# A change to a kernel

A Trainium2 kernel in raw Bass. Each change is traced through the code before it is run; then its result is given, and at the end why.

## The inputs

From the reference program:

~~~python
kernel_name = 'mk_xattn_seq_d2_seqx_r2_c85a3e'
~~~

The reference program's inputs, by name, type and shape:

~~~text
x: float32 [4, 2048, 512]
ctx_1024: float32 [4, 154, 512]
mask_BxS2_bf1: bool [4, 154]
L0_xattn_Wq: float32 [512, 512]
L0_xattn_Wk: float32 [512, 512]
L0_xattn_Wv: float32 [512, 512]
L0_xattn_Wo: float32 [512, 512]
L0_xattn_g_q: float32 [512]
L0_xattn_g_c: float32 [512]
L0_xattn_g_out: float32 [512]
L1_xattn_W_q: float32 [512, 128]
L1_xattn_W_k: float32 [512, 128]
L1_xattn_W_v: float32 [512, 128]
L1_xattn_W_o: float32 [128, 512]
L1_xattn_w1: float32 [512, 512]
L1_xattn_b1: float32 [512]
L1_xattn_w2: float32 [512, 512]
L1_xattn_b2: float32 [512]
~~~

## The kernel

This version passes the check below. Parts that the changes do not touch are left out, as marked.

~~~python
from contextlib import ExitStack
import concourse.bass as bass
from concourse import mybir
F32 = mybir.dt.float32
F16 = mybir.dt.float16
U8 = mybir.dt.uint8
ALU = mybir.AluOpType
ACT = mybir.ActivationFunctionType
AX = mybir.AxisListType
P = 128
D = 512
C = D // P
B, S, SK = 4, 2048, 154
# ... lines 14 to 17 left out
T = 512
SUB = T // P
NT = B * S // T
TPB = S // T
H0, D0 = 16, 32
H1, D1 = 8, 16
G0 = H0 // 4
G1 = H1 // 4
EPS = 1e-6
WS = 64.0
# ... lines 28 to 32 left out
class Steps:
    def __init__(self, names):
        self.names = names.split() if isinstance(names, str) else list(names)
        assert len(set(self.names)) == len(self.names)
        self.at = {n: i + 1 for i, n in enumerate(self.names)}
    def upto(self, turn, name):
        return turn * len(self.names) + self.at[name]
def nums(fmt, n):
    return [fmt.format(i) for i in range(n)]
def order_qm():
    return ["q0", "q1"] + [n for m in range(2, G0) for n in nums("m{}", 8 * m - 8)[8 * m - 16:] + [f"q{m}"]] \
        + nums("m{}", 32)[16:]
def order_scores():
    names = ["r0"] + nums("s0{}", 4)
    for g in range(G0 - 1):
        n = g + 1
        names += [f"r{n}", f"s{n}0", f"s{n}1", f"w{g}", f"s{n}2", f"s{n}3", f"v{g}"]
    return names + [f"w{G0 - 1}", f"v{G0 - 1}"]
PRE_ACT = Steps("sq sqr kst0")
PRE_POOL = Steps("r")
# ... lines 53 to 61 stand in the diff
ACT_A = Steps([n for g in range(G0) for n in [f"er{g}"] + nums(f"e{g}" + "{}", 4)]
              + ["dsb"] + nums("oh{}", G0) + nums("sqy{}", SUB)
# ... lines 64 to 75 stand in the diff
POOL_B = Steps(nums("xb{}", C))
# ... lines 77 to 83 stand in the diff
            **{f"r{g}": ("act", f"er{g}") for g in range(G0)}, "dt": ("dve", "dd"),
# ... lines 85 to 97 stand in the diff
    same = [u for u, bank in ring if bank == dict(ring)[unit]]
    k = same.index(unit)
    return (same[k - 1], 0) if k else (same[-1], 1)
def bank_f(unit):
    return dict(RING_F)[unit]
def bank_a(unit):
    return dict(RING_A)[unit]
def bank_b(unit):
    return dict(RING_B)[unit]
def static_first(t):
    return isinstance(t, int) and t == 0
def early(t):
    return isinstance(t, int) and t < 2
def static_last(t):
# ... lines 112 to 118 stand in the diff
            return stack.enter_context(nc.sbuf_tensor(name, shape, dt))
        def sem(name):
            return stack.enter_context(nc.semaphore(name))
        WQ, WO, W1, W2 = (sb(n, [P, 2, C, D], F16) for n in ("WQ", "WO", "W1", "W2"))
        WQ1 = sb("WQ1", [P, 2, C, P], F16)
        WO1 = sb("WO1", [P, 2, 1, D], F16)
        ident = sb("ident", [P, P])
        gout_b = sb("gout_b", [P, D])
        gq_c, gc_c, b1_c, b2_c = (sb(n, [P, C]) for n in ("gq_c", "gc_c", "b1_c", "b2_c"))
        one = sb("one", [P, 1])
# ... lines 129 to 135 left out
        V0r = img0[:, o:o + K0_VR].bitcast(F32).rearrange("p (m k) -> p m k", m=G0); o += K0_VR
# ... lines 137 to 139 left out
        K1st = img1[:, o:o + K1_ST].rearrange("p (h k) -> p h k", h=H1); o += K1_ST
        K1blk = img1[:, o:o + K1_BLK]; o += K1_BLK
        V1 = img1[:, o:o + K1_V].bitcast(F32).rearrange("p (h k) -> p h k", h=H1); o += K1_V
# ... lines 143 to 149 stand in the diff
        Qst = sb("Qst", [P, H0, T], F16)
        Pr = sb("Pr", [P, 10, T])
        Ou = ybuf
# ... lines 153 to 159 stand in the diff
        junk_y = sb("junk_y", [P, 2, D], F16)
        ss, r1, ssy, ry = (sb(n, [P, SUB]) for n in ("ss", "r1", "ssy", "ry"))
        ms, msy = sb("ms", [P, SUB]), sb("msy", [P, SUB])
        XT = sb("XT", [P, C, T])
        XS = sb("XS", [P, 2, C, T], F16)
        Q1s = sb("Q1s", [P, 2, T], F16)
        Q1st = sb("Q1st", [P, 4, T], F16)
        OD = sb("OD", [P, G1, T])
        rq1 = sb("rq1", [P, G1, SUB, 4])
# ... lines 169 to 175 stand in the diff
        mrow_u8 = sb("mrow_u8", [P, SK], U8)
        mcol_u8, mrem_u8, mval_u8 = (sb(n, [P, 1], U8) for n in ("mcol_u8", "mrem_u8", "mval_u8"))
        mcol, mrem = sb("mcol", [P, 1]), sb("mrem", [P, 1])
        quad, par, sel, valid = sb("quad", [P, 4]), sb("par", [P, 2]), sb("sel", [P, H1]), sb("valid", [P, 1])
        junk2 = sb("junk2", [P, D], F16)
# ... lines 181 to 198 left out
        psum = [stack.enter_context(nc.psum_tensor(f"bank{i}", [P, T], F32)) for i in range(8)]
        ring_f, ring_a, ring_b, bank_o, bank_d = psum[0:2], psum[2:4], psum[4:6], psum[6], psum[7]
        image0 = nc.dram_tensor("image0", [B * P, IMG0 // 2], F32, kind="Internal").ap()
        image1 = nc.dram_tensor("image1", [B * P, IMG1 // 2], F32, kind="Internal").ap()
        const_ready, weights_in, vec_in = sem("const_ready"), sem("weights_in"), sem("vec_in")
        stage_in = [sem(f"stage_in{i}") for i in range(6)]
        weight_hi, weight_split, weight_g = sem("weight_hi"), sem("weight_split"), sem("weight_g")
        pre_zero = sem("pre_zero")
        pre_act, pre_pool, pre_pe, pre_dve = (sem(n) for n in ("pre_act", "pre_pool", "pre_pe", "pre_dve"))
        ctx_in, image_out, images_free = sem("ctx_in"), sem("image_out"), sem("images_free")
        pre_tmp, pre_tmp2, pre_kt = sem("pre_tmp"), sem("pre_tmp2"), sem("pre_kt")
        N_ZERO = 9 + 6 + 1 + 4 * G1 + 2
# ... lines 211 to 216 stand in the diff
        N_STACK = 12 * 16
        block = stack.enter_context(nc.Block())
        BIG = [(wk, gc_c, lambda q, c: WKV[:, 0, q, c, :]), (wv, gc_c, lambda q, c: WKV[:, 1, q, c, :]),
               (wq, gq_c, lambda q, c: WQ[:, q, c, :]), (wo, None, lambda q, c: WO[:, q, c, :]),
               (w1t, None, lambda q, c: W1[:, q, c, :]), (w2t, None, lambda q, c: W2[:, q, c, :])]
        SMALL = [(wk1, lambda q: WKV1[:, 0, q, :, :].rearrange("p c n -> p (c n)")),
                 (wv1, lambda q: WKV1[:, 1, q, :, :].rearrange("p c n -> p (c n)")),
                 (wq1, lambda q: WQ1[:, q, :, :].rearrange("p c n -> p (c n)")),
# ... lines 225 to 229 left out
        def started(e):
            e.wait_ge(image_out, 32 * B)
# ... lines 232 to 235 left out
        def _(sp):
            for v, dst in ((gq, gq_c), (gc, gc_c), (b1, b1_c), (b2, b2_c)):
                sp.dma_start(dst[:, :], v).then_inc(vec_in, 16)
            sp.dma_start(gout_b[:, :], gout.rearrange("(a n) -> a n", a=1).to_broadcast([P, D])).then_inc(vec_in, 16)
# ... lines 240 to 248 left out
            def value(v):
                return v if isinstance(v, int) else sp.to_reg(v)
# ... lines 251 to 290 left out
            def load_image0(a):
                if not static_first(a):
                    sp.wait_ge(pe_a, PE_A.upto(a - 1, "v3"))
                sp.dma_start(img0[:, K0_BLK:].bitcast(F32),
                             image0[bass.ds(batch_of(a) * P, P), K0_BLK // 2:]).then_inc(kv0_in, 16)
            def stack1(b_):
                lo, hi = value(DVE_B.upto(b_, "ql")), value(ACT_B.upto(b_, "qh"))
                if not static_first(b_):
                    used = value(PE_B.upto(b_ - 1, "r1"))
                    sp.wait_ge(pe_b, used)
                sp.wait_ge(dve_b, lo)
                sp.wait_ge(act_b, hi)
# ... lines 303 to 306 left out
            def stack0(f):
                hi, lo = value(ACT_F.upto(f, "qh3")), value(DVE_F.upto(f, "ql3"))
                if not static_first(f):
                    used = value(PE_A.upto(f - 1, "r3"))
                    sp.wait_ge(pe_a, used)
                sp.wait_ge(act_f, hi)
                sp.wait_ge(dve_f, lo)
                for piece, part in enumerate((0, 0, 1)):
                    for j in range(4):
                        sp.dma_start(Qst[32 * piece:32 * piece + 32, j::4, :],
# ... lines 317 to 329 stand in the diff
                    read = value(DVE_A.upto(f - 1, "y3"))
                    sp.wait_ge(dve_a, read)
                sp.wait_ge(x_in, arrived)
# ... lines 333 to 344 stand in the diff
                if "a" in new:
                    load_image0(a)
# ... lines 347 to 351 left out
                    stack_max1(b_)
                if f is not None:
# ... lines 354 to 359 stand in the diff
                    for n in range(3):
                        store(b_, n)
                if f is not None:
                    stack_max0(f)
# ... lines 364 to 369 stand in the diff
            with sp.Fori(0, (NT - 4) // TPB) as k:
                for n in range(TPB):
# ... lines 372 to 374 left out
            step(NT - 1, NT - 2, NT - 3, None)
            step(None, NT - 1, NT - 2, None)
            step(None, None, NT - 1, None)
            for k in range(2):
                sp.wait_ge(out_done[k], 2 * 16 * NT)
        @block.gpsimd
        def _(pool):
            pool.memset(ident[:, :], 0.0).then_inc(const_ready, 1)
# ... lines 383 to 386 left out
            pool.memset(one[:, :], 1.0).then_inc(const_ready, 1)
# ... lines 388 to 391 left out
            pool.affine_select(out=sel[:, :], in_=sel[:, :], compare_op=ALU.is_gt, fill=1.0, base=0,
                               pattern=[[D1, H1]], channel_multiplier=-1).then_inc(const_ready, 1)
# ... lines 394 to 396 left out
            pool.affine_select(out=sel[:, :], in_=sel[:, :], compare_op=ALU.is_gt, fill=0.0, base=D1,
                               pattern=[[D1, H1]], channel_multiplier=-1).then_inc(const_ready, 1)
# ... lines 399 to 401 left out
            with pool.Fori(0, B) as b:
                pool.wait_ge(pre_dve, PRE_DVE.upto(b, "ms"))
                pool.tensor_tensor(rsc[:, :], msc[:, :], mhalf[:, 0:2], ALU.pow).then_inc(pre_pool, 1)
            started(pool)
# ... lines 406 to 420 stand in the diff
            def add_b2(b_, m):
# ... lines 422 to 430 stand in the diff
                    for n in range(2):
                        norm_y(a, n)
# ... lines 433 to 449 left out
        def _(act):
            act.wait_ge(weights_in, 16 * len(SMALL))
            for i, (_, dst) in enumerate(SMALL):
                act.activation(dst(0), stage_small[:, i, :], ACT.Copy, scale=WS).then_inc(weight_hi, 1)
            act.wait_ge(weight_g, 2)
            def weight_hi_part(i):
                _, g, dst = BIG[i]
                act.wait_ge(stage_in[i], 16)
                for c in range(C):
                    act.activation(dst(0, c), stage[i][:, c, :], ACT.Copy,
                                   scale=WS if g is None else g[:, c:c + 1]).then_inc(weight_hi, 1)
# ... lines 461 to 474 left out
            def norm_x(f, s):
                if s == 0:
                    act.wait_ge(x_in, 16 * f + 16)
                if s >= 2:
# ... lines 479 to 490 stand in the diff
                    act.wait_ge(stack0_in, N_STACK * f)
                act.activation(Qs[:, 0, m, :], ring_f[bank_f(f"q{m}")][:, :], ACT.Copy,
                               scale=QS0).then_inc(act_f, 1)
            def neg_max(f):
# ... lines 495 to 501 stand in the diff
                    act.wait_ge(pe_b, PE_B.upto(a - 2, f"v{g}"))
                act.wait_ge(pe_a, PE_A.upto(a, unit))
                act.activation(Pr[:, 5 * (g % 2) + j, :], ring_a[bank_a(unit)][:, :], ACT.Exp).then_inc(act_a, 1)
            def den(a):
                act.wait_ge(pe_a, PE_A.upto(a, "v3"))
                act.activation(Dsb[:, :], bank_d[:, :], ACT.Copy).then_inc(act_a, 1)
            def o_hi(a, m):
                if m == 0 and not static_first(a):
                    act.wait_ge(pe_a, PE_A.upto(a - 1, "y3"))
                act.wait_ge(dve_a, DVE_A.upto(a, f"on{m}"))
                act.activation(AO[:, 0, m, :], Ou[:, m, :], ACT.Copy).then_inc(act_a, 1)
            def y_sq(a, s):
                act.wait_ge(dve_a, DVE_A.upto(a, f"y{s}"))
                if s >= 2:
                    act.wait_ge(act_a, ACT_A.upto(a, f"sqy{s - 2}"))
# ... lines 517 to 524 stand in the diff
                act.activation(XS[:, 0, :, s * P:(s + 1) * P], src, ACT.Copy).then_inc(act_a, 1)
            def q1_hi(b_):
                act.wait_ge(pe_b, PE_B.upto(b_, "q"))
                if not static_first(b_):
                    act.wait_ge(stack1_in, N_STACK * b_)
                act.activation(Q1s[:, 0, :], ring_b[bank_b("q")][:, :], ACT.Copy, scale=QS1).then_inc(act_b, 1)
            def neg_max1(b_):
# ... lines 532 to 538 stand in the diff
                    act.wait_ge(pe_a, PE_A.upto(b_ + 1, f"v{g + 2}"))
                act.wait_ge(pe_b, PE_B.upto(b_, unit))
                act.activation(Pr[:, 5 * g + j, :], ring_b[bank_b(unit)][:, :], ACT.Exp).then_inc(act_b, 1)
            def od(b_, g):
                act.wait_ge(pe_b, PE_B.upto(b_, f"v{g}"))
                act.activation(OD[:, g, :], bank_o[:, :], ACT.Copy).then_inc(act_b, 1)
            def o1_hi(b_):
                act.wait_ge(pe_b, PE_B.upto(b_, "ot"))
                act.activation(O1s[:, 0, :], ring_b[bank_b("ot")][:, :], ACT.Copy).then_inc(act_b, 1)
            def x_split(b_, m):
                act.wait_ge(dve_b, DVE_B.upto(b_, f"xo{m}"))
                act.activation(XS[:, 0, m, :], XT[:, m, :], ACT.Copy).then_inc(act_b, 1)
            def hidden(b_, f):
                act.wait_ge(pe_b, PE_B.upto(b_, f"h{f}"))
                if f >= 2:
# ... lines 554 to 564 stand in the diff
                        norm_x(f, n)
                if a is not None:
# ... lines 567 to 645 left out
                if f is not None:
                    q_hi(f, 3)
# ... lines 648 to 667 stand in the diff
            for i in range(3, len(BIG)):
                weight_hi_part(i)
# ... lines 670 to 672 left out
            with act.Fori(1, NT - 2) as i:
                step(i + 2, i + 1, i)
            step(None, NT - 1, NT - 2)
            step(None, None, NT - 1)
        @block.vector
        def _(dve):
# ... lines 679 to 713 left out
            with dve.Fori(0, B) as b:
# ... lines 715 to 757 left out
                for layer in range(2):
# ... lines 759 to 780 left out
                    else:
                        dve.wait_ge(pre_pe, PRE_PE.upto(b, "kk"))
                        dve.tensor_scalar(KTs1[:, 0, 0, :], psum[2][:, 0:KA], 1.0 / WS, None, ALU.mult).then_inc(pre_kt, 1)
                        dve.wait_ge(pre_kt, 5 * b + 5)
                        dve.scalar_tensor_tensor(KTs1[:, 1, 0, :], psum[2][:, 0:KA], 1.0 / WS, KTs1[:, 0, 0, :],
                                                 ALU.mult, ALU.subtract).then_inc(pre_dve, 1)
# ... lines 787 to 800 left out
                        dve.tensor_scalar(V1[:, :, 0:D1], psum[6][:, 0:H1 * D1].rearrange("p (h d) -> p h d", h=H1),
                                          1.0 / WS, None, ALU.mult).then_inc(pre_dve, 1)
                        dve.wait_ge(pre_pe, PRE_PE.upto(b, "vr1"))
                        for j in range(4):
                            q = slice(32 * j, 32 * j + 32)
                            ins = dve.tensor_scalar(V1r[q, :, 32 * j:32 * j + D1], psum[7][q, 0:G1 * D1].rearrange(
                                "p (g d) -> p g d", g=G1), 1.0 / WS, None, ALU.mult)
# ... lines 808 to 828 stand in the diff
                    dve.wait_ge(stack0_in, N_STACK * f)
                dve.scalar_tensor_tensor(Qs[:, 1, m, :], ring_f[bank_f(f"q{m}")][:, :], QS0, Qs[:, 0, m, :],
                                         ALU.mult, ALU.subtract).then_inc(dve_f, 1)
            def maxima(f, n):
                m, s, half = n // 8, n % 8 // 2, n % 2
                dve.wait_ge(pe_f, PE_F.upto(f, f"m{n}"))
                dve.tensor_reduce(mx[:, s, 4 * m + 2 * half:4 * m + 2 * half + 2],
                                  ring_f[bank_f(f"m{n}")][:, 0:UNIT].rearrange("p (h k) -> p h k", h=2),
                                  AX.X, ALU.max).then_inc(dve_f, 1)
            def o_evac(a, m):
                if m == 0 and not static_first(a):
                    dve.wait_ge(pe_a, PE_A.upto(a - 1, "x2t3"))
                dve.wait_ge(pe_a, PE_A.upto(a, f"w{m}"))
                dve.tensor_copy(Ou[:, m, :], bank_o[:, :]).then_inc(dve_a, 1)
            def den(a):
                dve.wait_ge(pe_a, PE_A.upto(a, "dt"))
# ... lines 845 to 848 left out
                dve.tensor_copy(dst, main).then_inc(dve_a, 1)
                dve.wait_ge(dve_a, DVE_A.upto(a, "dm"))
                dve.tensor_tensor(rq[:, :, :].rearrange("p s (m j) -> p s m j", m=4), rest, dst, ALU.add).then_inc(dve_a, 1)
                dve.wait_ge(dve_a, DVE_A.upto(a, "dd"))
                dve.tensor_scalar(dq[:, :, :], rq[:, :, :], 1e-30, None, ALU.max).then_inc(dve_a, 1)
                dve.wait_ge(dve_a, DVE_A.upto(a, "dg"))
# ... lines 855 to 887 left out
            def maxima1(b_, n):
                s, j = n // 4, n % 4
                dve.wait_ge(pe_b, PE_B.upto(b_, f"m{n}"))
                dve.tensor_reduce(mx1[:, s, j::4], ring_b[bank_b(f"m{n}")][:, 0:UNIT].rearrange("p (h k) -> p h k", h=2),
                                  AX.X, ALU.max).then_inc(dve_b, 1)
            def o1_norm(b_, g):
                src = ring_b[bank_b(f"od{g}")][:, :].rearrange("p (s j k) -> p s j k", s=SUB, j=4)
                dve.wait_ge(pe_b, PE_B.upto(b_, f"od{g}"))
                dve.reciprocal(rq1[:, g, :, :].unsqueeze(3), src[:, :, :, D1:D1 + 1]).then_inc(dve_b, 1)
                dve.wait_ge(dve_b, DVE_B.upto(b_, f"rc{g}"))
                dst = On1[:, :, 64 * g:64 * g + 64].rearrange("p s (j d) -> p s j d", j=4)
                dve.tensor_tensor(dst, src[:, :, :, 0:D1], rq1[:, g, :, :].unsqueeze(3).to_broadcast([P, SUB, 4, D1]),
                                  ALU.mult).then_inc(dve_b, 1)
            def o1_lo(b_):
                dve.wait_ge(act_b, ACT_B.upto(b_, "oh"))
                dve.tensor_tensor(O1s[:, 1, :], ring_b[bank_b("ot")][:, :], O1s[:, 0, :], ALU.subtract).then_inc(dve_b, 1)
            def residual_x(b_, m):
                dve.wait_ge(pe_b, PE_B.upto(b_, f"xo{m}"))
                dve.scalar_tensor_tensor(XT[:, m, :], ring_b[bank_b(f"xo{m}")][:, :], 1.0 / WS, XT[:, m, :],
                                         ALU.mult, ALU.add).then_inc(dve_b, 1)
            def x_split(b_, m):
                dve.wait_ge(act_b, ACT_B.upto(b_, f"xh{m}"))
                dve.tensor_tensor(XS[:, 1, m, :], XT[:, m, :], XS[:, 0, m, :], ALU.subtract).then_inc(dve_b, 1)
            def hidden(b_, f):
                dve.wait_ge(act_b, ACT_B.upto(b_, f"h{f}"))
                dve.tensor_copy(HS[:, 0, f, :], Ht[:, f % 2, :]).then_inc(dve_b, 1)
                dve.wait_ge(dve_b, DVE_B.upto(b_, f"hh{f}"))
                dve.tensor_tensor(HS[:, 1, f, :], Ht[:, f % 2, :], HS[:, 0, f, :], ALU.subtract).then_inc(dve_b, 1)
# ... lines 916 to 922 stand in the diff
                    q1_lo(b_)
                    for n in range(4):
# ... lines 925 to 940 left out
                if a is not None:
                    o_evac(a, 3)
                    den(a)
# ... lines 944 to 956 stand in the diff
                        o_lo(a, n)
# ... lines 958 to 968 stand in the diff
                    o1_lo(b_)
                if f is not None:
                    for n in range(2, 4):
                        x_lo(f, n)
# ... lines 973 to 1062 left out
        def _(pe):
# ... lines 1064 to 1122 left out
            def free_f(f, unit):
                wait_bank(RING_F, READER_F, {"act": act_f, "dve": dve_f}, {"act": ACT_F, "dve": DVE_F}, f, unit)
                return ring_f[bank_f(unit)]
            def free_a(a, unit):
                wait_bank(RING_A, READER_A, {"act": act_a, "dve": dve_a}, {"act": ACT_A, "dve": DVE_A}, a, unit)
                return ring_a[bank_a(unit)]
# ... lines 1129 to 1144 stand in the diff
                    ins.then_inc(pe_f, 1)
            def max_unit(f, n):
                m, s, half = n // 8, n % 8 // 2, n % 2
                bank = free_f(f, f"m{n}")
                if n % 8 == 0:
                    pe.wait_ge(act_f, ACT_F.upto(f, f"qh{m}"))
                if n == 0:
                    pe.wait_ge(blk0_in, 16 * batch_of(f) + 16)
                pe.matmul(bank[:, 0:UNIT], Qs[:, 0, m, s * P:(s + 1) * P], Kblk[:, m, half * UNIT:(half + 1) * UNIT],
                          start=True, stop=True).then_inc(pe_f, 1)
            def max_transpose(f):
                bank = free_f(f, "mt")
                pe.wait_ge(dve_f, DVE_F.upto(f, "mx31"))
                for s in range(SUB):
                    ins = pe.transpose(bank[0:H0, s * P:(s + 1) * P], mx[:, s, :], ident[:, :])
                ins.then_inc(pe_f, 1)
            def scores(a, g, j):
                if g == 0 and j == 4:
                    pe.wait_ge(stack0_in, N_STACK * (a + 1))
                    pe.wait_ge(max0_in, 16 * a + 16)
# ... lines 1165 to 1174 left out
            def values_rest(a, g):
                if g:
                    pe.wait_ge(dve_a, DVE_A.upto(a, f"o{g - 1}"))
                elif not static_first(a):
                    if not early(a):
                        pe.wait_ge(act_b, ACT_B.upto(a - 2, "od1"))
# ... lines 1181 to 1183 left out
            def values(a, g):
# ... lines 1185 to 1189 left out
                ins.then_inc(pe_a, 1)
            def denominators(a, g):
# ... lines 1192 to 1195 left out
                pe.matmul(bank_d[32 * g:32 * g + 32, :], E0r[:, :], Pr[:, slot + 4, :],
                          start=False, stop=g == G0 - 1, skip_group_check=True).then_inc(pe_a, 1)
            def den_transpose(a):
                bank = free_a(a, "dt")
                pe.wait_ge(act_a, ACT_A.upto(a, "dsb"))
                for s in range(SUB):
                    ins = pe.transpose(bank[:, s * P:(s + 1) * P], Dsb[:, s * P:(s + 1) * P], ident[:, :])
# ... lines 1203 to 1211 stand in the diff
                if s == 0:
                    pe.wait_ge(dve_a, DVE_A.upto(a, f"ol{k}"))
                ins = split_chunk(bank[:, :], lambda p, c: AO[:, p, c, s * P:(s + 1) * P],
                             lambda q, c: WO[:, q, c, :], k, C)
                if k == C - 1:
                    ins.then_inc(pe_a, 1)
            def x2_transpose(a, s):
                bank = free_a(a, f"x2t{s}")
                pe.wait_ge(dve_a, DVE_A.upto(a, f"x2_{s}"))
                for c in range(C):
                    ins = pe.transpose(bank[:, c * P:(c + 1) * P], ybuf[:, s, c * P:(c + 1) * P], ident[:, :])
                ins.then_inc(pe_a, 1)
            def query1(b_, k):
                bank = free_b(b_, "q") if k == 0 else ring_b[bank_b("q")]
                if k == 0:
                    pe.wait_ge(dve_a, DVE_A.upto(b_, "x2l3"))
                ins = split_chunk(bank[:, :], lambda p, c: WQ1[:, p, c, :], lambda q, c: XS[:, q, c, :], k, C)
                if k == C - 1:
                    ins.then_inc(pe_b, 1)
            def max_unit1(b_, n):
                s, j = n // 4, n % 4
                bank = free_b(b_, f"m{n}")
                if n == 0:
                    pe.wait_ge(act_b, ACT_B.upto(b_, "qh"))
# ... lines 1236 to 1278 left out
            def o1_back(b_):
                bank = free_b(b_, "ot")
                pe.wait_ge(dve_b, DVE_B.upto(b_, "on1"))
                for s in range(SUB):
                    ins = pe.transpose(bank[:, s * P:(s + 1) * P], On1[:, s, :], ident[:, :])
                ins.then_inc(pe_b, 1)
            def project_out1(b_, m):
                bank = free_b(b_, f"xo{m}")
                if m == 0:
                    pe.wait_ge(dve_b, DVE_B.upto(b_, "ol"))
                split_matmul(bank[:, :], lambda p, c: WO1[:, p, c, m * P:(m + 1) * P],
                             lambda q, c: O1s[:, q, :], 1).then_inc(pe_b, 1)
            def hidden(b_, f, k):
                bank = free_b(b_, f"h{f}") if k == 0 else ring_b[bank_b(f"h{f}")]
                if f == 0:
                    pe.wait_ge(dve_b, DVE_B.upto(b_, f"xl{k}"))
                ins = split_chunk(bank[:, :], lambda p, c: W1[:, p, c, f * P:(f + 1) * P],
                             lambda q, c: XS[:, q, c, :], k, C)
                if k == C - 1:
                    ins.then_inc(pe_b, 1)
            def ffn_out(b_, m, k):
                bank = free_b(b_, f"f{m}") if k == 0 else ring_b[bank_b(f"f{m}")]
                if m == 0:
                    pe.wait_ge(dve_b, DVE_B.upto(b_, f"hl{k}"))
                ins = split_chunk(bank[:, :], lambda p, c: W2[:, p, c, m * P:(m + 1) * P],
# ... lines 1304 to 1316 stand in the diff
                        query1(b_, n)
                if a is not None:
# ... lines 1319 to 1418 left out
                    den_spread(a, 3)
                if b_ is not None:
# ... lines 1421 to 1434 stand in the diff
                    for n in range(2, 4):
                        project_out(a, 0, n)
                    for n in range(2):
                        project_out(a, 1, n)
                if b_ is not None:
# ... lines 1440 to 1448 stand in the diff
                    for n in range(2):
                        project_out1(b_, n)
# ... lines 1451 to 1582 left out
                    max_unit(f, 24)
                if a is not None:
# ... lines 1585 to 1592 stand in the diff
                    x2_transpose(a, 1)
# ... lines 1594 to 1608 stand in the diff
                    for n in range(30, 32):
                        max_unit(f, n)
# ... lines 1611 to 1619 left out
def kernel(x, ctx_1024, mask_BxS2_bf1, L0_xattn_Wq, L0_xattn_Wk, L0_xattn_Wv, L0_xattn_Wo, L0_xattn_g_q,
           L0_xattn_g_c, L0_xattn_g_out, L1_xattn_W_q, L1_xattn_W_k, L1_xattn_W_v, L1_xattn_W_o, L1_xattn_w1,
           L1_xattn_b1, L1_xattn_w2, L1_xattn_b2):
    import numpy as np
    import concourse.bacc as bacc
    from concourse.bass_utils import run_bass_kernel_spmd
    def by_chunk(v):
# ... lines 1627 to 1633 stand in the diff
        "wq1": L1_xattn_W_q, "wk1": L1_xattn_W_k, "wv1": L1_xattn_W_v, "wo1": L1_xattn_W_o,
        "w1t": np.asarray(L1_xattn_w1).T, "b1": by_chunk(L1_xattn_b1), "w2t": np.asarray(L1_xattn_w2).T, "b2": by_chunk(L1_xattn_b2),
    }
# ... lines 1637 to 1643 stand in the diff
~~~

## The check

Each version is built for the chip and then run in the instruction-level simulator with its race detector on. The run must end, and the outputs must be finite and agree with the reference within bounds. A version can fail by a data race, a semaphore race, a deadlock, NaN or inf, wrong values, a read of memory that it has not written, or a refusal by the build. The simulator fills memory that was never written with NaN and refuses most reads of bytes that still belong to an earlier tile.

## Change 1, to the kernel above

~~~diff
--- before.py
+++ after.py
@@ -53,9 +53,9 @@
 PRE_PE = Steps("ta0 tb0 ta1 tb1 k0 k1 k2 k3 v0 vr0 kk v1 vr1")
 PRE_DVE = Steps("masks ms sc0 cn0 ct0 sum0 mean0 ck0 cks0 ct1 sum1 mean1 ck1 cks1 "
                 "k0_0 k0_1 k0_2 k0_3 kst0 v0 vr0 kk km kst1 v1 vr1")
-PE_F = Steps(nums("xt{}", SUB) + order_qm() + ["mt"])
-ACT_F = Steps(nums("sq{}", SUB) + nums("xh{}", SUB) + nums("qh{}", G0) + ["negm"])
-DVE_F = Steps(["ms"] + nums("xn{}", SUB) + nums("xl{}", SUB)
+PE_F = Steps(["xb"] + order_qm() + ["mt"])
+ACT_F = Steps(nums("sq{}", SUB) + nums("xh{}", C) + nums("qh{}", G0) + ["negm"])
+DVE_F = Steps(["ms"] + nums("xn{}", C) + nums("xl{}", C)
               + ["ql0", "ql1"] + nums("mx{}", 8) + ["ql2"] + nums("mx{}", 16)[8:] + ["ql3"] + nums("mx{}", 32)[16:])
 POOL_F = Steps("r")
 PE_A = Steps(order_scores() + ["dt"] + nums("rb{}", G0) + nums("y{}", SUB) + nums("x2t{}", SUB))
@@ -64,12 +64,12 @@
               + [n for s in range(SUB) for n in (f"xf{s}", f"x2h{s}")])
 DVE_A = Steps(nums("o{}", G0) + ["dm", "dd", "dg", "rc"] + "on0 on1 ol0 on2 ol1 on3 ol2 ol3".split()
               + "y0 y1 ms0 y2 ms1 x2_0 y3 ms2 x2_1 x2l0 ms3 x2_2 x2l1 x2_3 x2l2 x2l3".split())
-POOL_A = Steps(nums("rr{}", G0) + nums("ry{}", SUB))
+POOL_A = Steps(nums("ry{}", SUB))
 PE_B = Steps(["q"] + nums("m{}", 16) + ["mt"]
              + [n for g in range(G1) for n in [f"r{g}"] + nums(f"s{g}" + "{}", 4) + [f"v{g}"]]
-             + ["od0", "od1", "ot"] + nums("xo{}", C) + nums("h{}", C) + nums("f{}", C) + nums("t{}", SUB))
+             + ["od0", "od1", "ot"] + nums("xo{}", C) + nums("h{}", C) + nums("f{}", C))
 ACT_B = Steps(["qh", "negm"] + [n for g in range(G1) for n in [f"er{g}"] + nums(f"e{g}" + "{}", 4) + [f"od{g}"]]
-              + ["oh"] + nums("xh{}", C) + nums("h{}", C) + nums("t{}", SUB))
+              + ["oh"] + nums("xh{}", C) + nums("h{}", C))
 DVE_B = Steps(["ql"] + nums("mx{}", 16) + ["rc0", "on0", "rc1", "on1", "ol"]
               + ["xo0", "xo1", "xl0", "xo2", "xl1", "xo3", "xl2", "xl3"]
               + [n for f in range(C) for n in (f"hh{f}", f"hl{f}")] + nums("f{}", C))
@@ -77,7 +77,7 @@
 def in_turn(units, banks):
     return [(u, banks[i % len(banks)]) for i, u in enumerate(units)]
 RING_F = in_turn(PE_F.names, (0, 1))
-READER_F = {**{f"xt{s}": ("dve", f"xl{s}") for s in range(SUB)}, **{f"q{m}": ("dve", f"ql{m}") for m in range(G0)},
+READER_F = {"xb": ("dve", f"xn{C - 1}"), **{f"q{m}": ("dve", f"ql{m}") for m in range(G0)},
             **{f"m{n}": ("dve", f"mx{n}") for n in range(32)}, "mt": ("act", "negm")}
 RING_A = in_turn([n for n in PE_A.names if n[0] not in "wv"], (0, 1))
 READER_A = {**{f"s{g}{j}": ("act", f"e{g}{j}") for g in range(G0) for j in range(4)},
@@ -85,13 +85,12 @@
             **{f"rb{m}": ("dve", f"on{m}") for m in range(G0)}, **{f"y{s}": ("dve", f"y{s}") for s in range(SUB)},
             **{f"x2t{s}": ("dve", f"x2l{s}") for s in range(SUB)}}
 RING_B = in_turn(["q"] + nums("m{}", 16) + ["mt"] + [n for g in range(G1) for n in [f"r{g}"] + nums(f"s{g}" + "{}", 4)] \
-    + ["od0", "od1", "ot"] + nums("xo{}", C) + nums("h{}", C) + nums("f{}", C) + nums("t{}", SUB), (0, 1))
+    + ["od0", "od1", "ot"] + nums("xo{}", C) + nums("h{}", C) + nums("f{}", C), (0, 1))
 READER_B = {"q": ("dve", "ql"), **{f"m{n}": ("dve", f"mx{n}") for n in range(16)}, "mt": ("act", "negm"),
             **{f"s{g}{j}": ("act", f"e{g}{j}") for g in range(G1) for j in range(4)},
             **{f"r{g}": ("act", f"er{g}") for g in range(G1)}, "od0": ("dve", "on0"), "od1": ("dve", "on1"),
             "ot": ("dve", "ol"), **{f"xo{m}": ("dve", f"xo{m}") for m in range(C)},
-            **{f"h{f}": ("act", f"h{f}") for f in range(C)}, **{f"f{m}": ("dve", f"f{m}") for m in range(C)},
-            **{f"t{s}": ("act", f"t{s}") for s in range(SUB)}}
+            **{f"h{f}": ("act", f"h{f}") for f in range(C)}, **{f"f{m}": ("dve", f"f{m}") for m in range(C)}}
 QS0 = D0 ** -0.5 / WS
 QS1 = D1 ** -0.5 / WS
 def bank_before(ring, unit):
@@ -112,7 +111,7 @@
     return isinstance(t, int) and t == NT - 1
 def batch_of(t):
     return t // TPB
-def build(nc, x, ctxt, mask, mask_col, wq, wk, wv, wo, gq, gc, gout, wq1, wk1, wv1, wo1, w1t, b1, w2t, b2, out):
+def build(nc, x, xt, ctxt, mask, mask_col, wq, wk, wv, wo, gq, gc, gout, wq1, wk1, wv1, wo1, w1t, b1, w2t, b2, out):
     stack = ExitStack()
     with stack:
         def sb(name, shape, dt=F32):
@@ -143,7 +142,7 @@
         V1r = img1[:, o:o + K1_VR].bitcast(F32).rearrange("p (g k) -> p g k", g=G1)
         xin = sb("xin", [P, SUB, D])
         xres = sb("xres", [P, SUB, D])
-        xn = sb("xn", [P, 2, D])
+        xt_in = sb("xt_in", [P, C, T])
         ybuf = sb("ybuf", [P, SUB, D])
         AT = sb("AT", [P, 2, C, T], F16)
         Qs = sb("Qs", [P, 2, G0, T], F16)
@@ -153,7 +152,8 @@
         AO = sb("AO", [P, 2, C, T], F16)
         Dsb = sb("Dsb", [P, T])
         mx = sb("mx", [P, SUB, H0])
-        negm = sb("negm", [H0, T], F16)
+        negs = sb("negs", [64, T], F16)
+        negm, negm1 = negs[0:H0, :], negs[32:32 + H1, :]
         dq = sb("dq", [P, SUB, H0])
         rq = sb("rq", [P, SUB, H0])
         junk = sb("junk", [P, D], F16)
@@ -169,7 +169,6 @@
         On1 = sb("On1", [P, SUB, P])
         O1s = sb("O1s", [P, 2, T], F16)
         mx1 = sb("mx1", [P, SUB, H1])
-        negm1 = sb("negm1", [H1, T], F16)
         Ht = sb("Ht", [P, 2, T])
         HS = sb("HS", [P, 2, C, T], F16)
         outb = sb("outb", [P, 2, D])
@@ -211,6 +210,7 @@
         pe_f, act_f, dve_f, pool_f = (sem(n) for n in ("pe_f", "act_f", "dve_f", "pool_f"))
         pe_a, act_a, dve_a, pool_a = (sem(n) for n in ("pe_a", "act_a", "dve_a", "pool_a"))
         pe_b, act_b, dve_b, pool_b = (sem(n) for n in ("pe_b", "act_b", "dve_b", "pool_b"))
+        xt_done = sem("xt_done")
         x_in, xres_in, blk0_in, kv0_in, kv1_in = (sem(n) for n in ("x_in", "xres_in", "blk0_in", "kv0_in", "kv1_in"))
         stack0_in, stack1_in, max0_in, max1_in = (sem(n) for n in ("stack0_in", "stack1_in", "max0_in", "max1_in"))
         out_done = [sem("out_done0"), sem("out_done1")]
@@ -317,13 +317,13 @@
                                      Qs[32 * j:32 * j + 32, part, :, :]).then_inc(stack0_in, 16)
             def stack_max1(b_):
                 sp.wait_ge(act_b, ACT_B.upto(b_, "negm"))
-                sp.dma_start(Q1st[96:98, :, :], negm1[:, :]).then_inc(max1_in, 16)
+                sp.dma_start(Q1st[96:98, :, :], negm1).then_inc(max1_in, 16)
             def stack_max0(f):
                 sp.wait_ge(act_f, ACT_F.upto(f, "negm"))
-                sp.dma_start(Qst[96:97, :, :], negm[:, :]).then_inc(max0_in, 16)
-            def store(b_, s):
-                sp.wait_ge(act_b, ACT_B.upto(b_, f"t{s}"))
-                sp.dma_start(out[bass.ds(b_ * T + s * P, P), :], outb[:, s % 2, :]).then_inc(out_done[s % 2], 16)
+                sp.dma_start(Qst[96:97, :, :], negm).then_inc(max0_in, 16)
+            def store(b_, m):
+                sp.wait_ge(dve_b, DVE_B.upto(b_, f"f{m}"))
+                sp.dma_start(out[m * P:(m + 1) * P, bass.ds(b_ * T, T)], outb[:, m % 2, :]).then_inc(out_done[m % 2], 16)
             def keep_x(f):
                 arrived = value(16 * f + 16)
                 if not static_first(f):
@@ -333,12 +333,16 @@
                 sp.dma_start(xres[:, :, :], xin[:, :, :]).then_inc(xres_in, 16)
             def load_x(t, read_by=None):
                 if read_by is not None:
-                    copied, squared, normed = (value(v) for v in (
-                        16 * read_by + 16, ACT_F.upto(read_by, "sq3"), DVE_F.upto(read_by, "xn3")))
+                    copied, squared = (value(v) for v in (16 * read_by + 16, ACT_F.upto(read_by, "sq3")))
                     sp.wait_ge(xres_in, copied)
                     sp.wait_ge(act_f, squared)
-                    sp.wait_ge(dve_f, normed)
                 sp.dma_start(xin[:, :, :], x[bass.ds(t * T, T), :].rearrange("(s p) d -> p s d", p=P)).then_inc(x_in, 16)
+            def load_xt(t, split_by=None):
+                if split_by is not None:
+                    hi, lo = value(ACT_F.upto(split_by, "xh3")), value(DVE_F.upto(split_by, "xl3"))
+                    sp.wait_ge(act_f, hi)
+                    sp.wait_ge(dve_f, lo)
+                sp.dma_start(xt_in[:, :, :], xt[:, bass.ds(t * T, T)].rearrange("(c p) n -> p c n", p=P)).then_inc(xt_done, 16)
             def step(f, a, b_, x_next, new=()):
                 if "b" in new:
                     load_image1(b_)
@@ -354,6 +358,7 @@
                     keep_x(f)
                 if x_next is not None:
                     load_x(x_next, read_by=f)
+                    load_xt(x_next, split_by=f)
                 if f is not None:
                     stack0(f)
                 if b_ is not None:
@@ -364,6 +369,7 @@
                 if b_ is not None:
                     store(b_, 3)
             load_x(0)
+            load_xt(0)
             step(0, None, None, 1, "f")
             step(1, 0, None, 2, "a")
             step(2, 1, 0, 3, "b")
@@ -406,15 +412,6 @@
             def norm_x(f):
                 pool.wait_ge(dve_f, DVE_F.upto(f, "ms"))
                 pool.tensor_tensor(r1[:, :], ms[:, :], mhalf[:, :], ALU.pow).then_inc(pool_f, 1)
-            def spread(a, m):
-                if m == 0:
-                    pool.wait_ge(dve_a, DVE_A.upto(a, "rc"))
-                if m >= 2:
-                    pool.wait_ge(pe_a, PE_A.upto(a, f"rb{m - 2}"))
-                pool.tensor_tensor(xn[:, m % 2, :].rearrange("p (s j r) -> p s j r", s=SUB, j=4),
-                                   rq[:, :, 4 * m:4 * m + 4].unsqueeze(3).to_broadcast([P, SUB, 4, D0]),
-                                   one[:, :].unsqueeze(2).unsqueeze(3).to_broadcast([P, SUB, 4, D0]),
-                                   ALU.mult).then_inc(pool_a, 1)
             def norm_y(a, s):
                 pool.wait_ge(dve_a, DVE_A.upto(a, f"ms{s}"))
                 pool.tensor_tensor(ry[:, s:s + 1], msy[:, s:s + 1], mhalf[:, 0:1], ALU.pow).then_inc(pool_a, 1)
@@ -422,9 +419,6 @@
                 pool.wait_ge(dve_b, DVE_B.upto(b_, f"xl{m}"))
                 pool.tensor_tensor(XT[:, m, :], XT[:, m, :], b2_c[:, m:m + 1].to_broadcast([P, T]), ALU.add).then_inc(pool_b, 1)
             def step(f, a, b_):
-                if a is not None:
-                    for n in range(4):
-                        spread(a, n)
                 if f is not None:
                     norm_x(f)
                 if a is not None:
@@ -479,12 +473,11 @@
                     act.wait_ge(act_f, ACT_F.upto(f, f"sq{s - 2}"))
                 act.activation(junk[:, :] if s % 2 else junk2[:, :], xin[:, s, :], ACT.Square,
                                accum_out=ss[:, s:s + 1]).then_inc(act_f, 1)
-            def x_hi(f, s):
-                if s == 0 and not static_first(f):
+            def x_hi(f, c):
+                if c == 0 and not static_first(f):
                     act.wait_ge(pe_f, PE_F.upto(f - 1, "q3"))
-                act.wait_ge(pe_f, PE_F.upto(f, f"xt{s}"))
-                act.activation(AT[:, 0, :, s * P:(s + 1) * P], ring_f[bank_f(f"xt{s}")][:, :].rearrange(
-                    "p (c q) -> p c q", c=C), ACT.Copy).then_inc(act_f, 1)
+                act.wait_ge(dve_f, DVE_F.upto(f, f"xn{c}"))
+                act.activation(AT[:, 0, c, :], xt_in[:, c, :], ACT.Copy).then_inc(act_f, 1)
             def q_hi(f, m):
                 act.wait_ge(pe_f, PE_F.upto(f, f"q{m}"))
                 if m == 0 and not static_first(f):
@@ -495,7 +488,7 @@
                 act.wait_ge(pe_f, PE_F.upto(f, "mt"))
                 if not static_first(f):
                     act.wait_ge(max0_in, 16 * f)
-                act.activation(negm[:, :], ring_f[bank_f("mt")][0:H0, :], ACT.Copy, scale=-1.0).then_inc(act_f, 1)
+                act.activation(negm, ring_f[bank_f("mt")][0:H0, :], ACT.Copy, scale=-1.0).then_inc(act_f, 1)
             def exps(a, g, j):
                 unit = f"s{g}{j}" if j < 4 else f"r{g}"
                 if g < 2 and j == 4 and not early(a):
@@ -517,8 +510,8 @@
                 act.activation(junk_y[:, s % 2, :], ybuf[:, s, :], ACT.Square,
                                accum_out=ssy[:, s:s + 1]).then_inc(act_a, 1)
             def x2_evac(a, s):
-                if not static_first(a):
-                    act.wait_ge(pe_b, PE_B.upto(a - 1, f"t{s}"))
+                if s == 0 and not static_first(a):
+                    act.wait_ge(dve_b, DVE_B.upto(a - 1, "f3"))
                 act.wait_ge(pe_a, PE_A.upto(a, f"x2t{s}"))
                 src = ring_a[bank_a(f"x2t{s}")][:, :].rearrange("p (c q) -> p c q", c=C)
                 act.activation(XT[:, :, s * P:(s + 1) * P], src, ACT.Copy).then_inc(act_a, 1)
@@ -532,7 +525,7 @@
                 act.wait_ge(pe_b, PE_B.upto(b_, "mt"))
                 if not static_first(b_):
                     act.wait_ge(max1_in, 16 * b_)
-                act.activation(negm1[:, :], ring_b[bank_b("mt")][0:H1, :], ACT.Copy, scale=-1.0).then_inc(act_b, 1)
+                act.activation(negm1, ring_b[bank_b("mt")][0:H1, :], ACT.Copy, scale=-1.0).then_inc(act_b, 1)
             def exps1(b_, g, j):
                 unit = f"s{g}{j}" if j < 4 else f"r{g}"
                 if j == 4 and not static_last(b_):
@@ -554,11 +547,6 @@
                     act.wait_ge(dve_b, DVE_B.upto(b_, f"hl{f - 2}"))
                 act.activation(Ht[:, f % 2, :], ring_b[bank_b(f"h{f}")][:, :], ACT.Relu, bias=b1_c[:, f:f + 1],
                                scale=1.0 / WS).then_inc(act_b, 1)
-            def out_copy(b_, s):
-                act.wait_ge(pe_b, PE_B.upto(b_, f"t{s}"))
-                if s >= 2 or not static_first(b_):
-                    act.wait_ge(out_done[s % 2], 16 * (2 * b_ + s // 2))
-                act.activation(outb[:, s % 2, :], ring_b[bank_b(f"t{s}")][:, :], ACT.Copy).then_inc(act_b, 1)
             def step(f, a, b_):
                 if f is not None:
                     for n in range(3):
@@ -648,20 +636,12 @@
                 if a is not None:
                     y_sq(a, 3)
                     x2_evac(a, 0)
-                if b_ is not None:
-                    out_copy(b_, 0)
                 if a is not None:
                     x2_evac(a, 1)
-                if b_ is not None:
-                    out_copy(b_, 1)
                 if a is not None:
                     x2_evac(a, 2)
-                if b_ is not None:
-                    out_copy(b_, 2)
                 if a is not None:
                     x2_evac(a, 3)
-                if b_ is not None:
-                    out_copy(b_, 3)
                 if f is not None:
                     neg_max(f)
             step(0, None, None)
@@ -808,21 +788,17 @@
                         ins.then_inc(pre_dve, 1)
             weight_lo_part(2)
             started(dve)
-            def norm_x(f, s):
-                if s == 0:
-                    dve.wait_ge(act_f, ACT_F.upto(f, "sq3"))
-                    dve.tensor_scalar(ms[:, :], ss[:, :], 1.0 / D, EPS, ALU.mult, ALU.add).then_inc(dve_f, 1)
-                    dve.wait_ge(pool_f, POOL_F.upto(f, "r"))
-                    if not static_first(f):
-                        dve.wait_ge(pe_a, PE_A.upto(f - 1, "rb3"))
-                if s >= 2:
-                    dve.wait_ge(pe_f, PE_F.upto(f, f"xt{s - 2}"))
-                dve.tensor_scalar(xn[:, s % 2, :], xin[:, s, :], r1[:, s:s + 1], None, ALU.mult).then_inc(dve_f, 1)
-            def x_lo(f, s):
-                dve.wait_ge(act_f, ACT_F.upto(f, f"xh{s}"))
-                q = slice(s * P, (s + 1) * P)
-                dve.tensor_tensor(AT[:, 1, :, q], ring_f[bank_f(f"xt{s}")][:, :].rearrange("p (c q) -> p c q", c=C),
-                                  AT[:, 0, :, q], ALU.subtract).then_inc(dve_f, 1)
+            def mean_x(f):
+                dve.wait_ge(act_f, ACT_F.upto(f, "sq3"))
+                dve.tensor_scalar(ms[:, :], ss[:, :], 1.0 / D, EPS, ALU.mult, ALU.add).then_inc(dve_f, 1)
+            def x_normed(f, c):
+                if c == 0:
+                    dve.wait_ge(xt_done, 16 * f + 16)
+                    dve.wait_ge(pe_f, PE_F.upto(f, "xb"))
+                dve.tensor_tensor(xt_in[:, c, :], ring_f[bank_f("xb")][:, :], xt_in[:, c, :], ALU.mult).then_inc(dve_f, 1)
+            def x_lo(f, c):
+                dve.wait_ge(act_f, ACT_F.upto(f, f"xh{c}"))
+                dve.tensor_tensor(AT[:, 1, c, :], xt_in[:, c, :], AT[:, 0, c, :], ALU.subtract).then_inc(dve_f, 1)
             def q_lo(f, m):
                 dve.wait_ge(act_f, ACT_F.upto(f, f"qh{m}"))
                 if m == 0 and not static_first(f):
@@ -916,7 +892,9 @@
             def residual_out(b_, m):
                 dve.wait_ge(pe_b, PE_B.upto(b_, f"f{m}"))
                 dve.wait_ge(pool_b, POOL_B.upto(b_, f"xb{m}"))
-                dve.scalar_tensor_tensor(XT[:, m, :], ring_b[bank_b(f"f{m}")][:, :], 1.0 / WS, XT[:, m, :],
+                if m >= 2 or not static_first(b_):
+                    dve.wait_ge(out_done[m % 2], 16 * (2 * b_ + m // 2))
+                dve.scalar_tensor_tensor(outb[:, m % 2, :], ring_b[bank_b(f"f{m}")][:, :], 1.0 / WS, XT[:, m, :],
                                          ALU.mult, ALU.add).then_inc(dve_b, 1)
             def step(f, a, b_):
                 if b_ is not None:
@@ -944,13 +922,14 @@
                     for n in range(2):
                         o_norm(a, n)
                 if f is not None:
-                    norm_x(f, 0)
+                    mean_x(f)
+                    x_normed(f, 0)
                 if a is not None:
                     o_lo(a, 0)
                     o_norm(a, 2)
                     o_lo(a, 1)
                 if f is not None:
-                    norm_x(f, 1)
+                    x_normed(f, 1)
                 if a is not None:
                     o_norm(a, 3)
                     for n in range(2, 4):
@@ -958,11 +937,11 @@
                 if b_ is not None:
                     o1_norm(b_, 0)
                 if f is not None:
-                    norm_x(f, 2)
+                    x_normed(f, 2)
                 if b_ is not None:
                     o1_norm(b_, 1)
                 if f is not None:
-                    norm_x(f, 3)
+                    x_normed(f, 3)
                     for n in range(2):
                         x_lo(f, n)
                 if b_ is not None:
@@ -1129,16 +1108,16 @@
             def free_b(b_, unit):
                 wait_bank(RING_B, READER_B, {"act": act_b, "dve": dve_b}, {"act": ACT_B, "dve": DVE_B}, b_, unit)
                 return ring_b[bank_b(unit)]
-            def x_transpose(f, s):
-                bank = free_f(f, f"xt{s}")
-                pe.wait_ge(dve_f, DVE_F.upto(f, f"xn{s}"))
-                for c in range(C):
-                    ins = pe.transpose(bank[:, c * P:(c + 1) * P], xn[:, s % 2, c * P:(c + 1) * P], ident[:, :])
+            def x_spread(f):
+                bank = free_f(f, "xb")
+                pe.wait_ge(pool_f, POOL_F.upto(f, "r"))
+                for s in range(SUB):
+                    ins = pe.transpose(bank[:, s * P:(s + 1) * P], r1[:, s:s + 1].to_broadcast([P, P]), ident[:, :])
                 ins.then_inc(pe_f, 1)
             def query(f, m, k):
                 bank = free_f(f, f"q{m}") if k == 0 else ring_f[bank_f(f"q{m}")]
-                if m == 0 and k == 0:
-                    pe.wait_ge(dve_f, DVE_F.upto(f, "xl3"))
+                if m == 0:
+                    pe.wait_ge(dve_f, DVE_F.upto(f, f"xl{k}"))
                 ins = split_chunk(bank[:, :], lambda p, c: WQ[:, p, c, m * P:(m + 1) * P],
                              lambda q, c: AT[:, q, c, :], k, C)
                 if k == C - 1:
@@ -1203,9 +1182,10 @@
                 ins.then_inc(pe_a, 1)
             def den_spread(a, m):
                 bank = free_a(a, f"rb{m}")
-                pe.wait_ge(pool_a, POOL_A.upto(a, f"rr{m}"))
+                if m == 0:
+                    pe.wait_ge(dve_a, DVE_A.upto(a, "rc"))
                 for s in range(SUB):
-                    ins = pe.transpose(bank[:, s * P:(s + 1) * P], xn[:, m % 2, s * P:(s + 1) * P], ident[:, :])
+                    ins = pe.transpose(bank[:, s * P:(s + 1) * P], rq[:, s, 4 * m:4 * m + 4].unsqueeze(2).to_broadcast([P, 4, D0]), ident[:, :])
                 ins.then_inc(pe_a, 1)
             def project_out(a, s, k):
                 bank = free_a(a, f"y{s}") if k == 0 else ring_a[bank_a(f"y{s}")]
@@ -1304,13 +1284,6 @@
                              lambda q, c: HS[:, q, c, :], k, C)
                 if k == C - 1:
                     ins.then_inc(pe_b, 1)
-            def out_transpose(b_, s):
-                bank = free_b(b_, f"t{s}")
-                if s == 0:
-                    pe.wait_ge(dve_b, DVE_B.upto(b_, "f3"))
-                for c in range(C):
-                    ins = pe.transpose(bank[:, c * P:(c + 1) * P], XT[:, c, s * P:(s + 1) * P], ident[:, :])
-                ins.then_inc(pe_b, 1)
             def step(f, a, b_):
                 if b_ is not None:
                     for n in range(3):
@@ -1421,14 +1394,12 @@
                     values1_rest(b_, 1)
                     values1(b_, 1)
                 if f is not None:
-                    x_transpose(f, 0)
+                    x_spread(f)
                 if b_ is not None:
                     o1_transpose(b_, 0)
                 if a is not None:
                     for n in range(2):
                         project_out(a, 0, n)
-                if f is not None:
-                    x_transpose(f, 1)
                 if b_ is not None:
                     o1_transpose(b_, 1)
                 if a is not None:
@@ -1440,9 +1411,6 @@
                     o1_back(b_)
                 if a is not None:
                     project_out(a, 1, 2)
-                if f is not None:
-                    for n in range(2, 4):
-                        x_transpose(f, n)
                 if a is not None:
                     project_out(a, 1, 3)
                 if b_ is not None:
@@ -1585,8 +1553,6 @@
                     x2_transpose(a, 0)
                 if f is not None:
                     max_unit(f, 25)
-                if b_ is not None:
-                    out_transpose(b_, 0)
                 if f is not None:
                     max_unit(f, 26)
                 if a is not None:
@@ -1594,15 +1560,10 @@
                 if f is not None:
                     for n in range(27, 29):
                         max_unit(f, n)
-                if b_ is not None:
-                    for n in range(1, 3):
-                        out_transpose(b_, n)
                 if f is not None:
                     max_unit(f, 29)
                 if a is not None:
                     x2_transpose(a, 2)
-                if b_ is not None:
-                    out_transpose(b_, 3)
                 if a is not None:
                     x2_transpose(a, 3)
                 if f is not None:
@@ -1627,7 +1588,7 @@
         return np.asarray(v).reshape(C, P).T
     nc = bacc.Bacc("TRN2", target_bir_lowering=False, num_devices=1)
     arrays = {
-        "x": np.asarray(x).reshape(B * S, D), "ctxt": np.asarray(ctx_1024).reshape(B * SK, D),
+        "x": np.asarray(x).reshape(B * S, D), "xt": np.asarray(x).reshape(B * S, D).T, "ctxt": np.asarray(ctx_1024).reshape(B * SK, D),
         "mask": np.asarray(mask_BxS2_bf1).view(np.uint8), "mask_col": np.asarray(mask_BxS2_bf1).view(np.uint8).reshape(B * SK, 1),
         "wq": L0_xattn_Wq, "wk": L0_xattn_Wk, "wv": L0_xattn_Wv, "wo": L0_xattn_Wo,
         "gq": by_chunk(L0_xattn_g_q), "gc": by_chunk(L0_xattn_g_c), "gout": L0_xattn_g_out,
@@ -1637,7 +1598,7 @@
     arrays = {n: np.ascontiguousarray(a) for n, a in arrays.items()}
     aps = {n: nc.dram_tensor(n, a.shape, mybir.dt.from_np(a.dtype), kind="ExternalInput").ap()
            for n, a in arrays.items()}
-    out = nc.dram_tensor("out", (B * S, D), F32, kind="ExternalOutput").ap()
+    out = nc.dram_tensor("out", (D, B * S), F32, kind="ExternalOutput").ap()
     build(nc, *aps.values(), out)
     result = run_bass_kernel_spmd(nc, [arrays], core_ids=[0])
-    return result.results[0]["out"].reshape(B, S, D)
+    return result.results[0]["out"].T.reshape(B, S, D)
~~~

### Trace

1. Hunks in order.
- Steps: PE_F starts with one `xb` in place of `xt0..3`. ACT_F and DVE_F keep their counts (C = SUB = 4). POOL_A loses `rr`; PE_B and ACT_B lose `t`.
- Rings and readers: READER_F gets `xb` → `xn3`; RING_B loses four units.
- `build` takes `xt`. `xn` goes and `xt_in` [P,4,512] F32 comes. `negm` and `negm1` become slices of `negs`. Semaphore `xt_done` is new.
- SP: stacks take the new slices; `store` waits `dve_b` and writes transposed `out`; `load_x` drops one wait; `load_xt` is new.
- Pool: `spread` removed.
- ACT: `x_hi` reads `xt_in`; negative maxima write the slices; `x2_evac` waits `f3`; `out_copy` removed.
- DVE: `mean_x`, `x_normed`, `x_lo` by chunk; `residual_out` writes `outb`.
- PE: `x_spread`, per-chunk query wait, `den_spread` from `rq`, no output transposes.
- Host: `xt` input, transposed output.

2. Ring F. The units are xb, q0, q1, m0..7, q2, m8..15, q3, m16..31, mt: 38. xb is index 0, bank 0. The last bank 0 unit is index 36, m31, so `free_f(f,"xb")` waits `mx31` of f-1. mt is index 37, bank 1. q1 is the next bank 0 unit and waits `xn3`, the last DVE read of xb. No ACT instruction reads xb. The PE/DVE collision on that bank is closed by these waits.

3. Ring B. 1+16+1+10+3+4+4+4 = 43 units. f3 is index 42, bank 0; q is index 0, also bank 0. Query1 of b+1 waits `f3` of b. m0 in bank 1 waits `f2` of b. The odd count does no harm, because `bank_before` follows the fixed mapping.

4. Are the values of xb right? `pe.transpose(bank[:, s*P:(s+1)*P], r1[:, s:s+1].to_broadcast([P,P]), ident)` gives bank[p, 128s+q] = r1[q,s]. The x load puts token 128s+q at partition q, slot s, so column n carries token n's factor. `xt_in[p,c,n]` is feature 128c+p of token n. The product is the old normalised, transposed x. The instruction has one PSUM input and one SBUF input, which VectorE allows.

5. r1, ms and ss across turns. Pool writes r1(f+1) after `ms` of f+1. DVE reaches that only after `x_normed(f,0)` waited xb(f), and that count comes from the fourth transpose; matmuls complete in program order. That wait also implies pool finished reading ms(f). ACT rewrites ss after its `x_hi(f,0)` waited `xn0`, which follows `ms` on DVE. All three are ordered.

6. xt_in. The DMA adds 16 to `xt_done`; DVE waits 16f+16: 16 at f=0, 32 at f=1, 256 at f=15. The refill waits `xh3` and `xl3` of f, the last readers. The next load cannot be in flight during an earlier wait, so there is no mixed count. `x_lo` waits `xh{c}`, which waited `xn{c}`, closing the same-engine read after write on DVE.

7. AT. `x_hi(f,0)` waits q3 of f-1, and every `x_lo` follows an xh. `query(f,0,k)` waits `xl{k}`, covering both halves of chunk k; later m follow on PE. In `load_x`, is dropping the `xn3` wait safe? The printed readers of xin are the squares and the copy to xres, both still waited.

8. negs. ACT writes partitions 0..15 and 32..39; the reads by DMA are of the same disjoint rows. Starts 0 and 32 are quadrant starts. `max0_in` and `max1_in` still guard reuse. The slices are already access patterns, and their shapes [16,512] and [8,512] are unchanged.

9. den_spread. `rq[:, s, 4m:4m+4].unsqueeze(2).to_broadcast([P,4,D0])` yields partition 32j+r = head 4m+j, as the removed spread did. PE waits `rc` at m=0. DVE's next rq write follows `dt` of a+1, after rb3 of a on PE. The operand has a zero step and two free dims, 128 columns in all. Does the builder take a three-dimensional transpose input? The Trainium skill describes operands as step/count pairs in up to four dims, which admits it; the builder's own shape test is not shown.

10. Output. `residual_out` waits `out_done[m%2]` ≥ 16(2b+m//2). At b=0, m=0 and 1 have no wait, m=2 and 3 wait 16. At b=1: 32, 32, 48, 48. At b=15, m=3 waits 496; the end wait is 512. Each equals all stores of that parity already issued, so neither outb reuse nor a mixed count is open. `store` writes rows 128m of D and columns 512b, and the host transposes back.

11. XT and XS. `x2_evac(a,0)` waits `f3` of a-1; DVE's f3 waited PE's f3, which is after every h. So XT's last read and PE's reads of XS precede the rewrites. The removed `t` waits lose nothing here.

12. Can the new waits form a cycle? First, DVE `x_normed(f,0)` now stops for xb, which PE issues after `values1(b_,1)`. Before xb, PE needs rb3, whose bank needs on1; DVE issues on1 before `ms`. Pool now starts its step with `norm_x`, needing only `ms`. The remaining link is ACT: `exps1(b_,1,..)` must not follow `o_hi(a,2)`. ACT lines 567 to 645 are left out.

13. Second cycle candidate: `residual_out(b,2)` waits store(b,0). SP issues that after `stack0(f)`, which waits `qh3` and `ql3`. If DVE put f2 ahead of `q_lo(f,3)`, it would hang. ACT's `q_hi(f,3)` is printed directly before `y_sq(a,3)` and `x2_evac(a,0)`, so ACT reaches qh3 before waiting `f3`. DVE lines 973 to 1062, with the order of ql3 and f2, are left out. PE has q3 ahead of m16, and the old first output transpose stood after m25, so f units probably lie among m16..m24; this is an inference, not a closure.

14. For f3 the wait is store(b,1), also ahead of `stack_max0(f)` on SP. store(b,3) comes after it, and `negm` follows the x2_evacs on ACT, which need f3 but not store(b,3). That part has no cycle.

15. Space. +8192 for xt_in, -4096 for xn, -1024 for negm1: +3072 bytes per partition. The image sizes are in left-out lines, so the total cannot be formed. The merge of the two maxima buffers suggests little room.

16. Weighing. No race or wrong value is found in the printed lines. The riskiest new access is DVE's write into `outb`, closed by its `out_done[m % 2]` wait. What stays open is that wait's place relative to `ql3`, the ACT order of step 12, the space total, and the builder's view of the broadcast transpose. The forecast is a pass, with a hang as the main alternative.

Verdict before the run: it passes the check (chance of passing: 69 in 100).

### Result

The version was refused by the build.

~~~text
AssertionError: matmul: the stationary operand (lhsT) lowers to [[64, 128], [1, 4], [0, 32]], which must be a [K, M] pattern with exactly one free dimension (got 3 dims including the partition dim); slice or rearrange lhsT so its free dims merge (the compiler back end: "RHS AP can only have one free dimension")
  line 1041, in build: @block.tensor
  line 1575, in _: step(1, 0, None)
  line 1378, in step: den_spread(a, 0)
  line 1188, in den_spread: ins = pe.transpose(bank[:, s * P:(s + 1) * P], rq[:, s, 4 * m:4 * m + 4].unsqueeze(2).to_broadcast([P, 4, D0]), ident[:, :])
~~~

## Trying a fix

The message names `den_spread(a, 0)` in `step(1, 0, None)`. The stationary operand lowers to `[[64, 128], [1, 4], [0, 32]]`: 64 = SUB * H0 is the row of `rq`, the 4 comes from the slice `4 * m:4 * m + 4`, and step 0 with count 32 is the D0 repeat. Steps 1 and 0 cannot merge, so two free dims remain where one is allowed. The changed line that moved the broadcast from the removed `spread` into `pe.transpose` set it off; step 9 left this question open. A repair must give partition 32j+r the factor of head 4m+j through patterns with one free dim. One 32-column transpose for each j does this without a buffer. The operand of `x_spread`, one column repeated, already has a single free dim and needs no repair.

~~~diff
--- before.py
+++ after.py
@@ -1186,5 +1186,7 @@
                     pe.wait_ge(dve_a, DVE_A.upto(a, "rc"))
                 for s in range(SUB):
-                    ins = pe.transpose(bank[:, s * P:(s + 1) * P], rq[:, s, 4 * m:4 * m + 4].unsqueeze(2).to_broadcast([P, 4, D0]), ident[:, :])
+                    for j in range(4):
+                        ins = pe.transpose(bank[D0 * j:D0 * j + D0, s * P:(s + 1) * P],
+                                           rq[:, s, 4 * m + j:4 * m + j + 1].to_broadcast([P, D0]), ident[:, :])
                 ins.then_inc(pe_a, 1)
             def project_out(a, s, k):
~~~

Each operand is now one column repeated 32 times, the form `x_spread` uses. Outputs start at partitions 0, 32, 64 and 96, as those of `denominators` do, and together cover the bank. The increment stays on the last of 16 transposes, so the counts hold, and space is unchanged. The new risk is a transpose into an offset column tile. Behind it stands the possible hang of steps 12 and 13, which the build error hid. Chance of passing: 76 in 100.

The patched version was refused by the build.

~~~text
DOES NOT COMPILE: (Matmult: I-4028)Source Kernel "kernel:"File "kernel.py",line 1189 [INTERNAL_ERROR] [NCC_IBIR151] PSUM partition on transpose matrix multiplication outputs must be 0, got partition 32 instead!
[cut]
~~~

### A second try, on top of the first

The first fault is gone: no pattern of free dims is refused now. The first patch fell short, because it brought in a new one. The message says that the output of a transpose matrix multiplication must start at PSUM partition 0 and got 32. That is j = 1 of `bank[D0 * j:D0 * j + D0, ...]`, where D0 = 32; j = 2 and 3 would give 64 and 96. The rule is on transposes: `denominators` writes `bank_d[32 * g:32 * g + 32, :]` with an ordinary matmul. A repair can keep the one-column operands and the four output blocks without transpose mode. `lhsT.T @ rhs` with `ident` as the moving operand gives `rq[q, s, 4m+j]` at partition 32j+r, column 128s+q. The other printed transposes start at partition 0.

~~~diff
--- before.py
+++ after.py
@@ -1187,6 +1187,7 @@
                 for s in range(SUB):
                     for j in range(4):
-                        ins = pe.transpose(bank[D0 * j:D0 * j + D0, s * P:(s + 1) * P],
-                                           rq[:, s, 4 * m + j:4 * m + j + 1].to_broadcast([P, D0]), ident[:, :])
+                        ins = pe.matmul(bank[D0 * j:D0 * j + D0, s * P:(s + 1) * P],
+                                        rq[:, s, 4 * m + j:4 * m + j + 1].to_broadcast([P, D0]), ident[:, :],
+                                        start=True, stop=True)
                 ins.then_inc(pe_a, 1)
             def project_out(a, s, k):
~~~

An ordinary F32 matmul may write at partitions 32, 64 and 96, and each sum has one nonzero product, so the factors are kept. Every matmul is a closed group on its own columns; a later start in the same quadrant clears bits but not data, by the Trainium skill's page on PSUM. The last matmul still carries the one increment. Risks are the simulator's view of those repeated starts, rounding, and the hidden wait order of steps 12 and 13. Chance of passing: 77 in 100.

The patched version passed the check.

The run confirms the patch in the simulator's check; the patched version was not run on a chip. It cures the fault: the one-column operands satisfy the rule on free dimensions, and ordinary matmuls may write the four blocks. No wait is added and Pool's `spread` stays removed. The patch gives up the short form: 16 matmuls for each `m` in place of four transposes. The repeated starts in a quadrant passed. No other printed place needs mending.

## Why change 1 failed

The builder's rule, stated in its message, is one free dimension for the stationary operand, and a transpose passes its input as that operand. Before the change, `spread` wrote the repeated values densely into `xn`, so PE read 128 contiguous columns. The first try met a second rule, from the compiler back end: the output of a transpose must start at PSUM partition 0. Ordinary matmuls, as in `denominators`, may start at later quadrants.

On a chip. The build refuses this version, so no program exists and nothing reaches a chip.

The trace in hindsight. Step 9 went wrong. It saw "a zero step and two free dims" and then said that the Trainium skill's step/count pairs in up to four dims "admits it". That general operand layout was taken to cover the stationary operand without a check, while the builder's rule is narrower.

The printed code gave a warning. The old kernel spent a Pool instruction per group and a two-slot scratch buffer to make the repeat dense, and `x_spread` in the same change broadcasts along one dimension only. Step 9 left the builder's shape test open, and step 16 named it among the open points, but the forecast was still a pass with a hang as the main alternative.

The ring indices of steps 2 and 3, the semaphore values of steps 6 and 10 and the 3072 bytes of step 15 hold. The orders left open in steps 12 and 13 and the space total are not faults: the patched version leaves them untouched, and it passed.

To carry over. When a change feeds a broadcast or sliced view straight to a transpose or matmul as its stationary operand, write out the step and count of each free dimension and check that they merge into one. A general four-dimensional operand layout does not settle this. If the transpose is then split into blocks, check its output's start partition too.
